# A change to a kernel

A Trainium2 kernel in raw Bass. Each change is traced through the code before it is run; then its result is given, and at the end why.

## The inputs

The reference program's inputs, by name, type and shape:

~~~text
x: float32 [1250, 1024]
src: int32 [20000]
dst: int32 [20000]
edge_type_8: int32 [20000]
L0_gnn_rms_w: float32 [1024]
L0_gnn_W_down: float32 [1024, 256]
L0_gnn_Wl: float32 [256, 256]
L0_gnn_Wr: float32 [256, 256]
L0_gnn_att: float32 [4, 64]
L0_gnn_W_up: float32 [256, 1024]
L1_gnn_W: float32 [1024, 1024]
L1_gnn_a: float32 [1, 2048]
L2_gnn_weight: float32 [8, 1024, 1024]
L2_gnn_root: float32 [1024, 1024]
L2_gnn_bias: float32 [1024]
L2_gnn_w_gate: float32 [2048, 1024]
L2_gnn_b_gate: float32 [1024]
L3_gnn_W: float32 [1024, 1024]
L3_gnn_b: float32 [1024]
~~~

## The kernel

This version passes the check below. Parts that the changes do not touch are left out, as marked.

~~~python
import concourse.bass as bass
from concourse import mybir
from contextlib import ExitStack
F32 = mybir.dt.float32
F32R = mybir.dt.float32r
F16 = mybir.dt.float16
I32 = mybir.dt.int32
ALU = mybir.AluOpType
ACT = mybir.ActivationFunctionType
AX = mybir.AxisListType
P = 128
N = 1250
D = 1024
E = 20000
NT = -(-N // P)
NP = NT * P
TAIL = N - (NT - 1) * P
KD = D // P
HALF = 512
R = 8
HID, H, DH = 256, 4, 64
HK = HID // P
# ... lines 23 to 32 left out
class Phase(ExitStack):
    def __init__(self, nc):
        super().__init__()
        self.nc, self.sems = nc, []
        self.callback(self.clear)
# ... lines 38 to 40 left out
    def clear(self):
        self.nc.clear_and_free_semaphores(self.sems)
        self.nc.all_engine_barrier()
# ... lines 44 to 46 left out
    def up(self, instruction, by=1):
# ... lines 48 to 50 left out
class LayerNormRelu:
    def __init__(self, ctx, nc, tag, ps, src_tiles=None):
        def sem(name):
            return ctx.sem(f"{tag}_{name}")
        def sb(name, shape, dt):
            return ctx.enter_context(nc.sbuf_tensor(f"{tag}_{name}", shape, dt))
        self.nc, self.ps = nc, ps
        self.h = sb("h", [P, 2, D], F32)
        self.hi = sb("hi", [P, 2, KD, P], F32R)
        self.lo = sb("lo", [P, 2, KD, P], F32R)
# ... lines 61 to 66 left out
    def turn(self, pe, ident, b):
        pe.wait_ge(self.h_ready, b + 1)
        for half in range(2):
            if b >= 2:
                pe.wait_ge(self.lo_ready, 2 * (b - 2) + half + 1)
            for k in range(4):
                last = self.nc.tensor.transpose(self.ps[2 * (b % 2) + half][:, k * P:(k + 1) * P],
                                                self.h[:, b % 2, (4 * half + k) * P:(4 * half + k + 1) * P], ident)
            last.then_inc(self.turned, 1)
    def part_hi(self, act, b):
        for half in range(2):
# ... lines 78 to 80 left out
            self.nc.scalar.activation(self.hi[:, b % 2, 4 * half:4 * half + 4, :].rearrange("p k n -> p (k n)"),
                                      self.ps[2 * (b % 2) + half][:, :], ACT.Copy).then_inc(self.hi_ready, 1)
    def part_lo(self, dve, b):
        for half in range(2):
            dve.wait_ge(self.hi_ready, 2 * b + half + 1)
            self.nc.vector.tensor_tensor(self.lo[:, b % 2, 4 * half:4 * half + 4, :].rearrange("p k n -> p (k n)"),
                                         self.ps[2 * (b % 2) + half][:, :],
                                         self.hi[:, b % 2, 4 * half:4 * half + 4, :].rearrange("p k n -> p (k n)").bitcast(F32),
                                         ALU.subtract).then_inc(self.lo_ready, 1)
    def product(self, pe, b, w_hi, w_lo, banks, width=D, w_ready=None):
        cuts = [(c, min(HALF, width - c)) for c in range(0, width, HALF)]
        for k in range(KD):
            if k % 4 == 0:
                pe.wait_ge(self.lo_ready, 2 * b + k // 4 + 1)
            if w_ready is not None and b == 0:
                pe.wait_ge(w_ready, k + 1)
            for a, w, first, end in ((self.hi, w_hi, k == 0, False), (self.hi, w_lo, False, False),
                                     (self.lo, w_hi, False, k == KD - 1)):
                for bank, (c, n) in zip(banks, cuts):
                    last = self.nc.tensor.matmul(bank[:, 0:n], a[:, b % 2, k, :], w[:, k, c:c + n],
                                                 start=first, stop=end)
        last.then_inc(self.used, 1)
        return last
# ... lines 104 to 127 left out
def act_h(nc, act, ln, X, s, b):
    if b >= 2:
        act.wait_ge(ln.turned, 2 * (b - 2) + 2)
    nc.scalar.activation(ln.h[:, b % 2, :], X[:, b, :], ACT.Relu, bias=s.shift[:, b:b + 1],
                         scale=s.rstd[:, b:b + 1]).then_inc(ln.h_ready, 1)
class Weights:
    def __init__(self, ctx, nc, tag, dram, width=D):
# ... lines 135 to 138 left out
        self.hi = ctx.enter_context(nc.sbuf_tensor(f"{tag}_hi", [P, KD, width], F32R))
        self.lo = ctx.enter_context(nc.sbuf_tensor(f"{tag}_lo", [P, KD, width], F32R))
# ... lines 141 to 148 left out
    def part_hi(self, act, k):
        act.wait_ge(self.loaded[k % 2], 16 * (k // 2 + 1))
        self.nc.scalar.activation(self.hi[:, k, :], self.stage[:, k % 2, :], ACT.Copy).then_inc(self.hi_out, 1)
    def part_lo(self, dve, k):
        dve.wait_ge(self.hi_out, k + 1)
        self.nc.vector.tensor_tensor(self.lo[:, k, :], self.stage[:, k % 2, :], self.hi[:, k, :].bitcast(F32),
                                     ALU.subtract).then_inc(self.lo_out, 1)
def row_broadcast(dram_row, width):
    return dram_row.rearrange("(a n) -> a n", a=1).to_broadcast([P, width])
def edge_phase(nc, a, t, cst, X, ps, keep, st):
    with Phase(nc) as ctx:
        def sb(name, shape, dt=F32):
            return ctx.enter_context(nc.sbuf_tensor("e_" + name, shape, dt))
        def sem(name):
            return ctx.sem("e_" + name)
        ident, tri, ones_w = cst["ident"], cst["tri"], cst["weigh"]
        ln = LayerNormRelu(ctx, nc, "n0", ps)
        st.begin(ctx, "s0")
        wd = Weights(ctx, nc, "wd", a["L0_gnn_W_down"], HID)
        rms = sb("rms", [P, KD])
        wlr = sb("wlr", [P, HK, 2 * HID])
        wlr_hi, wlr_lo = sb("wlr_hi", [P, HK, 2 * HID], F32R), sb("wlr_lo", [P, HK, 2 * HID], F32R)
        att = sb("att", [P, HID])
        zero = sb("zero", [P, 6400])
        sumsq, meansq, rroot, rrms = sb("sumsq", [P, NT]), sb("meansq", [P, NT]), sb("rroot", [P, NT]), sb("rrms", [P, NT])
        sq = sb("sq", [P, D])
        xd = sb("xd", [P, 2, HID])
        xd_hi, xd_lo = sb("xd_hi", [P, 2, HK, P], F32R), sb("xd_lo", [P, 2, HK, P], F32R)
        xlr = sb("xlr", [P, 2, 2 * HID])
        sg, sv, sw = sb("sg", [P, HID]), sb("sv", [P, HID]), sb("sw", [P, HID])
# ... lines 179 to 195 left out
        idx_d = [sb(f"idx_d{u}", [P, G], I32) for u in range(2)]
        gl = [sb(f"gl{u}", [P, G, HID]) for u in range(2)]
        gr = [sb(f"gr{u}", [P, G, HID]) for u in range(2)]
        gv = sb("gv", [P, G, HID])
        logit = sb("logit", [P, G, H])
        pay = [sb(f"pay{u}", [P, G, PAY]) for u in range(2)]
        s_x = [sem(f"x_in{i}") for i in range(NT)]
        s_w, s_edges, s_rms = sem("w_in"), sem("edges_in"), sem("rms_in")
        s_xtail = sem("x_tail_zero")
        s_zero, s_cleared = sem("zero_ready"), [sem("pairs_cleared"), sem("typed_cleared")]
        s_rms_done = sem("wd_scaled")
        s_ss, s_ms, s_rr, s_rrms = sem("sumsq"), sem("meansq"), sem("rroot"), sem("rrms")
        s_xd, s_xdT, s_xdhi, s_xdlo, s_xlmm, s_xl = (sem(n) for n in (
            "xd_ready", "xd_turned", "xd_hi", "xd_lo", "lr_done", "xlr_ready"))
        s_wl_hi, s_wl_lo = sem("wlr_hi_out"), sem("wlr_lo_out")
        s_tab, s_xa = [sem("tab0"), sem("tab1")], sem("xl_kept")
        s_chain, s_self, s_iota, s_selfidx = sem("v_chain"), sem("self_pay_ready"), sem("iota"), sem("self_idx_ready")
        s_keys = sem("keys_ready")
        s_krow, s_krow_out, s_eq, s_mult = sem("krow_turned"), sem("krow_out"), sem("eq_ready"), sem("mult_done")
        s_idx, s_gl, s_gr, s_pay = sem("idx_ready"), [sem("gl0"), sem("gl1")], [sem("gr0"), sem("gr1")], sem("pay_ready")
        s_put = sem("pairs_put")
        s_free, s_landed, s_begun = sem("gathered_read"), sem("puts_landed"), sem("gather_begun")
# ... lines 218 to 229 stand in the diff
        @block.sync
        def _(sp):
            for b in range(NT):
                rows = P if b < NT - 1 else TAIL
                if b == NT - 1:
                    sp.wait_ge(s_xtail, 1)
                sp.dma_start(X[0:rows, b, :], a["x"][b * P:b * P + rows, :]).then_inc(s_x[b], 16)
            with nc.allow_non_contiguous_dma(reason="1024 scales, one per partition and tile"):
                sp.dma_start(rms[:, :], a["L0_gnn_rms_w"].rearrange("(k p) -> p k", p=P)).then_inc(s_rms, 16)
            for j, w in enumerate(("L0_gnn_Wl", "L0_gnn_Wr")):
                sp.dma_start(wlr[:, :, j * HID:(j + 1) * HID], a[w].rearrange("(k p) n -> p k n", p=P)).then_inc(s_w, 16)
            sp.dma_start(att[:, :], row_broadcast(a["L0_gnn_att"].rearrange("h d -> (h d)"), HID)).then_inc(s_w, 16)
            wd.load(sp)
            for b in range(NT):
# ... lines 244 to 250 stand in the diff
            nc.gpsimd.iota(slot_i[:, :], pattern=[[P, G]], base=0, channel_multiplier=1).then_inc(s_iota, 1)
            pool.wait_ge(s_cleared[0], 16 * (NP * NP * PAY // (P * 6400) + 1))
            pool.wait_ge(s_selfidx, 1)
            for b in range(NT):
                pool.wait_ge(s_self, b + 1)
                pool.indirect_dma_start(out=pairs[:, :], out_offset=bass.IndirectOffsetOnAxis(ap=self_idx[:, b:b + 1], axis=0),
                                        in_=self_pay[:, b, :], in_offset=None, compute_op=ALU.add).then_inc(s_put, 16)
            pool.wait_ge(s_tab[0], 16 * NT)
            pool.wait_ge(s_tab[1], 16 * NT)
            pool.wait_ge(s_put, 16 * NT)
            nc.gpsimd.sem_inc(s_landed, 1)
            def gather(i, u):
                pool.wait_ge(s_idx, 2 * i + u + 1)
                pool.wait_ge(s_free, 2 * i + u + 1)
                nc.gpsimd.sem_inc(s_begun, 1)
                for j in range(G):
                    pool.indirect_dma_start(out=gl[u][:, j, :], out_offset=None, in_=xl_dram[:, :],
                                            in_offset=bass.IndirectOffsetOnAxis(ap=idx_s[u][:, j:j + 1], axis=0)).then_inc(s_gl[u], 16)
                    pool.indirect_dma_start(out=gr[u][:, j, :], out_offset=None, in_=xr_dram[:, :],
                                            in_offset=bass.IndirectOffsetOnAxis(ap=idx_d[u][:, j:j + 1], axis=0)).then_inc(s_gr[u], 16)
            def put(i, u):
                pool.wait_ge(s_pay, 2 * i + u + 1)
                pool.wait_ge(s_put, (2 * i + u) * 16 * G + 16 * NT)
                nc.gpsimd.sem_inc(s_landed, 1)
                for j in range(G):
                    pool.indirect_dma_start(out=pairs[:, :], out_offset=bass.IndirectOffsetOnAxis(ap=pair_idx[u][:, j:j + 1], axis=0),
                                            in_=pay[u][:, j, :], in_offset=None, compute_op=ALU.add).then_inc(s_put, 16)
            gather(0, 0)
            with pool.Fori(0, CH // 2 - 1) as i:
                gather(i, 1)
                put(i, 0)
                gather(i + 1, 0)
                put(i, 1)
            gather(CH // 2 - 1, 1)
# ... lines 285 to 308 stand in the diff
                    nc.scalar.activation(sq[:, :], ln.h[:, b % 2, :], ACT.Square, accum_out=sumsq[:, b:b + 1]).then_inc(s_ss, 1)
# ... lines 310 to 332 stand in the diff
                nc.scalar.activation(krow[q][:, :], ps[q][:, :], ACT.Copy).then_inc(s_krow_out, 1)
            nc.scalar.sem_inc(s_krow_out, 2)
            with act.Fori(0, CH) as i:
                keys_out(2 * i, 0)
                keys_out(2 * i + 1, 1)
        @block.vector
        def _(dve):
            chain = Count(s_chain)
            def link(ins):
                chain.up(ins)
                dve.wait_ge(s_chain, chain.n)
            link(nc.vector.memset(X[:, NT - 1, :], 0.0))
            nc.vector.sem_inc(s_xtail, 1)
            for tile in (src, dst, typ):
                last = nc.vector.memset(tile[:, :], 0)
            link(last)
            nc.vector.sem_inc(s_xtail, 1)
            nc.vector.memset(zero[:, :], 0.0).then_inc(s_zero, 1)
            for b in range(NT):
                dve.wait_ge(s_x[b], 16)
                st.tile(X, b, link)
            dve.wait_ge(s_rms, 16)
            for k in range(KD):
                dve.wait_ge(wd.loaded[k % 2], 16 * (k // 2 + 1))
                nc.vector.tensor_scalar(wd.stage[:, k % 2, :], wd.stage[:, k % 2, :], rms[:, k:k + 1], None, ALU.mult).then_inc(s_rms_done, 1)
                wd.part_lo(dve, k)
            dve.wait_ge(s_wl_hi, 1)
            nc.vector.tensor_tensor(wlr_lo[:, :, :], wlr[:, :, :], wlr_hi[:, :, :].bitcast(F32), ALU.subtract).then_inc(s_wl_lo, 1)
# ... lines 361 to 363 left out
            link(nc.vector.tensor_scalar(node_f[:, :], node_f[:, :], float(NP + 1), None, ALU.mult))
            nc.vector.tensor_copy(self_idx[:, :], node_f[:, :]).then_inc(s_selfidx, 1)
            link(nc.vector.tensor_copy(slot[:, :], slot_i[:, :]))
            link(nc.vector.tensor_scalar(live[:, :], slot[:, 0:1], float(EP), None, ALU.is_lt))
            link(nc.vector.tensor_scalar(spill[0][:, :], slot[:, :], float(NP * NP), None, ALU.add))
            link(nc.vector.tensor_scalar(spill[1][:, :], slot[:, :], float(R * NP * NP), None, ALU.add))
            dve.wait_ge(s_edges, 48)
            link(nc.vector.scalar_tensor_tensor(out=key[0][:, 0:EC], in0=dst[:, 0:EC], scalar=float(NP), in1=src[:, 0:EC], op0=ALU.mult, op1=ALU.add))
            link(nc.vector.scalar_tensor_tensor(out=key[1][:, 0:EC], in0=typ[:, :], scalar=float(NP), in1=src[:, 0:EC], op0=ALU.mult, op1=ALU.add))
            link(nc.vector.scalar_tensor_tensor(out=key[1][:, 0:EC], in0=key[1][:, 0:EC], scalar=float(NP), in1=dst[:, 0:EC], op0=ALU.mult, op1=ALU.add))
            for q in range(2):
                link(nc.vector.memset(key[q][:, EC:EC + G], 0.0))
                sp_all = spill[q][:, :].unsqueeze(1).to_broadcast([P, CH, G])
                k3, r3 = (v[q][:, 0:EC].rearrange("p (c g) -> p c g", g=G) for v in (key, rel))
                link(nc.vector.tensor_tensor(r3, k3, sp_all, ALU.subtract))
                link(nc.vector.tensor_scalar(rel[q][:, :], rel[q][:, :], live[:, 0:1], None, ALU.mult))
                link(nc.vector.tensor_tensor(k3, r3, sp_all, ALU.add))
                link(nc.vector.tensor_copy(kcol[q][:, :], key[q][:, 0:G]))
            nc.vector.sem_inc(s_keys, 1)
            def self_loops(c):
                dve.wait_ge(s_xl, c + 1)
                nc.vector.tensor_copy(keep_xl[:, c, :, 0:DH], xlr[:, c % 2, 0:HID].rearrange("p (h d) -> p h d", d=DH)).then_inc(s_xa, 1)
                link(nc.vector.tensor_tensor(sg[:, :], xlr[:, c % 2, 0:HID], xlr[:, c % 2, HID:2 * HID], ALU.add))
                link(nc.vector.scalar_tensor_tensor(out=sv[:, :], in0=sg[:, :], scalar=0.2, in1=sg[:, :], op0=ALU.mult, op1=ALU.max))
                link(nc.vector.tensor_tensor(sw[:, :], sv[:, :], att[:, :], ALU.mult))
# ... lines 389 to 406 stand in the diff
            before = chain.n
            nc.vector.sem_inc(s_eq, 2)
            nc.vector.sem_inc(s_free, 2)
            def chunk(i, u, at):
                steps = [0]
                def step(ins):
                    ins.then_inc(s_chain, 1)
                    steps[0] += 1
                    dve.wait_ge(s_chain, at + steps[0])
                n = 2 * i + u
                cols = bass.ds(n * G, G)
                after = bass.ds(n * G + G, G)
                nc.vector.tensor_copy(idx_s[1 - u][:, :], src[:, after])
                step(nc.vector.tensor_copy(idx_d[1 - u][:, :], dst[:, after]))
                nc.vector.sem_inc(s_idx, 1)
                for q in range(2):
                    dve.wait_ge(s_krow_out, 2 * n + q + 3)
                    dve.wait_ge(s_mult, 2 * n + q + 1)
                    for g in range(G):
                        ins = nc.vector.tensor_scalar(eq[q][:, g, :], krow[q][:, :], key[q][:, bass.ds(n * G + g, 1)], None, ALU.is_equal)
                    step(ins)
                    diagonal = eq[q][:, :, :].rearrange("p g (c e) -> p (g c) e", e=P)[:, 0:G * G:G + 1, :]
# ... lines 429 to 435 left out
                step(nc.vector.scalar_tensor_tensor(out=gv[:, :, :], in0=gl[u][:, :, :], scalar=0.2, in1=gl[u][:, :, :], op0=ALU.mult, op1=ALU.max))
                nc.vector.sem_inc(s_free, 1)
                step(nc.vector.tensor_tensor(gv[:, :, :], gv[:, :, :], att[:, :].unsqueeze(1).to_broadcast([P, G, HID]), ALU.mult))
                step(nc.vector.tensor_reduce(logit[:, :, :].rearrange("p g h -> p (g h)"), gv[:, :, :].rearrange("p g (h d) -> p (g h) d", d=DH), axis=AX.X, op=ALU.add))
                dve.wait_ge(s_landed, n + 1)
                for q in range(2):
                    dve.wait_ge(s_mult, 2 * n + q + 3)
                    m = mult[q][:, :] if q == 0 else mult8[:, cols]
                    step(nc.vector.tensor_copy(m, ps[2 + q][:, 0:G]))
                    step(nc.vector.tensor_scalar(lead[q][:, :], m, LATER, None, ALU.is_lt))
                    step(nc.vector.tensor_tensor(row_f[q][:, :], lead[q][:, :], rel[q][:, cols], ALU.mult))
                    step(nc.vector.tensor_tensor(pair_idx[u][:, :] if q == 0 else idx8[:, cols], row_f[q][:, :], spill[q][:, :], ALU.add))
                step(nc.vector.tensor_tensor(pay[u][:, :, 1:PAY], logit[:, :, :], mult[0][:, :].unsqueeze(2).to_broadcast([P, G, H]), ALU.mult))
                step(nc.vector.tensor_copy(pay[u][:, :, 0:1], mult[0][:, :].unsqueeze(2)))
                nc.vector.sem_inc(s_pay, 1)
                return steps[0]
            per = 18
            with dve.Fori(0, CH // 2) as i:
                got = chunk(i, 0, i * (2 * per) + before)
                assert got == per, got
                chunk(i, 1, i * (2 * per) + (before + per))
        @block.tensor
# ... lines 458 to 477 stand in the diff
                    for k in range(HK):
                        for x_, w_, first, end in ((xd_hi, wlr_hi, k == 0, False), (xd_hi, wlr_lo, False, False), (xd_lo, wlr_hi, False, k == HK - 1)):
                            last = nc.tensor.matmul(ps[6 + c % 2][:, :], x_[:, c % 2, k, :], w_[:, k, :], start=first, stop=end)
                    last.then_inc(s_xlmm, 1)
            pe.wait_ge(ln.lo_ready, 2 * NT)
            nc.tensor.sem_inc(s_mult, 2)
            with pe.Fori(0, CH) as i:
                pe.wait_ge(s_keys, i + 1)
                for q in range(2):
                    pe.wait_ge(s_krow_out, 2 * i + 2)
                    for g in range(G):
                        last = nc.tensor.transpose(ps[q][:, g * P:(g + 1) * P],
                                                   kcol[q][:, g:g + 1].to_broadcast([P, P]), ident[:, :])
                    last.then_inc(s_krow, 1)
                for q in range(2):
                    pe.wait_ge(s_eq, 2 * i + q + 3)
                    for j in range(G):
                        for g in range(G):
                            nc.tensor.matmul(ps[2 + q][:, j:j + 1], eq[q][:, g, j * P:(j + 1) * P],
                                             ones_w[:, (1 if g < j else 0):(2 if g < j else 1)], start=(g == 0), stop=False)
                        last = nc.tensor.matmul(ps[2 + q][:, j:j + 1], eqd[q][:, j, :], ones_w[:, 2:3], start=False, stop=True)
                    last.then_inc(s_mult, 1)
def pair_phase(nc, a, t, cst, X, ps, keep, st):
    with Phase(nc) as ctx:
        def sb(name, shape, dt=F32):
            return ctx.enter_context(nc.sbuf_tensor("p_" + name, shape, dt))
        def sem(name):
            return ctx.sem("p_" + name)
        ident = cst["ident"]
        row = [sb(f"row{u}", [P, NP, PAY]) for u in range(2)]
        cnt = [sb(f"cnt{u}", [P, NP]) for u in range(2)]
        inv, off = sb("inv", [P, NP]), sb("off", [P, NP])
        lg, pr, pc = sb("lg", [P, NP]), sb("pr", [P, 2, NP]), sb("pc", [P, 2, NP])
# ... lines 511 to 513 left out
        agg = sb("agg", [P, HID])
# ... lines 515 to 517 left out
        s_w, s_whi, s_wlo = sem("wu_in"), sem("wu_hi_out"), sem("wu_lo_out")
# ... lines 519 to 529 left out
        def _(sp):
            sp.dma_start(wu[:, :, :], a["L0_gnn_W_up"].rearrange("(k p) n -> p k n", p=P)).then_inc(s_w, 16)
            for b in range(NT):
                if b >= 2:
                    sp.wait_ge(s_row_free, b - 1)
                sp.dma_start(row[b % 2][:, :, :], rows_dram[b * P * NP:(b + 1) * P * NP, :].rearrange("(p n) w -> p n w", p=P)).then_inc(s_row[b % 2], 16)
# ... lines 536 to 543 left out
        def _(dve):
# ... lines 545 to 555 left out
            def finish(b):
# ... lines 557 to 563 left out
                nc.vector.tensor_tensor(agg_lo[:, :, :].rearrange("p k n -> p (k n)"), ps[5][:, 0:HID],
                                        agg_hi[:, :, :].rearrange("p k n -> p (k n)").bitcast(F32), ALU.subtract).then_inc(s_alo, 1)
            dve.wait_ge(s_whi, 1)
            nc.vector.tensor_tensor(wu_lo[:, :, :], wu[:, :, :], wu_hi[:, :, :].bitcast(F32), ALU.subtract).then_inc(s_wlo, 1)
# ... lines 568 to 605 left out
        def _(act):
            act.wait_ge(s_w, 16)
            nc.scalar.activation(wu_hi[:, :, :], wu[:, :, :], ACT.Copy).then_inc(s_whi, 1)
            def evac(n):
                for c, (k0, kn) in enumerate(CUTS):
# ... lines 611 to 613 left out
                    nc.scalar.activation(pT[:, n % 2, k0:k0 + kn, :].rearrange("p k n -> p (k n)"), ps[(3 * n + c) % 4][:, 0:kn * P], ACT.Copy).then_inc(s_pT, 1)
            def agg_hi_out(b):
# ... lines 616 to 618 left out
                nc.scalar.activation(agg_hi[:, :, :].rearrange("p k n -> p (k n)"), ps[5][:, 0:HID], ACT.Copy).then_inc(s_ahi, 1)
# ... lines 620 to 631 left out
        def _(pe):
            def turn_up(b):
# ... lines 634 to 636 left out
                for k in range(HK):
                    last = nc.tensor.transpose(ps[5][:, k * P:(k + 1) * P], agg[:, k * P:(k + 1) * P], ident[:, :])
# ... lines 639 to 642 left out
                for k in range(HK):
                    for x_, w_, first, end in ((agg_hi, wu_hi, k == 0, False), (agg_hi, wu_lo, False, False), (agg_lo, wu_hi, False, k == HK - 1)):
                        for n in range(2):
                            last = nc.tensor.matmul(ps[6 + n][:, :], x_[:, k, :], w_[:, k, n * HALF:(n + 1) * HALF], start=first, stop=end)
                last.then_inc(s_up, 1)
            def turn_p(n):
                pe.wait_ge(s_pc, n + 1)
                for c, (k0, kn) in enumerate(CUTS):
# ... lines 651 to 653 left out
                    for k in range(kn):
                        last = nc.tensor.transpose(ps[g % 4][:, k * P:(k + 1) * P], pc[:, n % 2, (k0 + k) * P:(k0 + k + 1) * P], ident[:, :])
# ... lines 656 to 673 left out
def product_phase(nc, a, t, cst, X, ps, st, tag, weight, finish, new_norm=True):
    with Phase(nc) as ctx:
        ln = LayerNormRelu(ctx, nc, tag, ps)
# ... lines 677 to 722 left out
        def _(pe):
            ln.turn(pe, cst["ident"][:, :], 0)
            for b in range(NT):
                if b + 1 < NT:
                    ln.turn(pe, cst["ident"][:, :], b + 1)
                if b >= 2:
                    pe.wait_ge(done, b - 1)
                ln.product(pe, b, w.hi, w.lo, [ps[4 + 2 * (b % 2)], ps[5 + 2 * (b % 2)]], w_ready=w.lo_out)
class Finish:
    def __init__(self, nc, ctx, ln, done, ps, X):
        self.nc, self.ln, self.done, self.ps, self.X = nc, ln, done, ps, X
# ... lines 734 to 750 left out
def attention_phase(nc, a, t, cst, X, ps, st, h1, al, ar):
    a_row = a["L1_gnn_a"].rearrange("a n -> (a n)")
    class F(Finish):
# ... lines 754 to 761 left out
        def scalar(self, act, b):
            act.wait_ge(self.ln.used, b + 1)
            for n in range(2):
                last = nc.scalar.activation(h1[:, b, n * HALF:(n + 1) * HALF], self.bank(b, n)[:, :], ACT.Copy)
            last.then_inc(self.done, 1)
        def vector(self, dve, b):
# ... lines 768 to 770 left out
            for j, out in enumerate((al, ar)):
                if 2 * b + j > 0:
                    dve.wait_ge(self.chain, 2 * b + j)
                nc.vector.tensor_tensor_reduce(out=self.prod[:, :], in0=h1[:, b, :], in1=self.vec[:, j * D:(j + 1) * D], scale=1.0, scalar=0.0,
# ... lines 775 to 778 left out
def neighbour_phase(nc, a, t, cst, X, ps, st, h1, al, ar, dinv, keep):
    with Phase(nc) as ctx:
        def sb(name, shape, dt=F32):
            return ctx.enter_context(nc.sbuf_tensor("q_" + name, shape, dt))
        def sem(name):
            return ctx.sem("q_" + name)
        ident, ones = cst["ident"], cst["ones"]
        p = sb("p", [P, NT, NP])
        al_row = sb("al_row", [P, NP])
        u1, u2, ex = sb("u1", [P, 2, NP]), sb("u2", [P, 2, NP]), sb("ex", [P, 2, NP])
# ... lines 789 to 796 left out
        s_agg, s_neg, s_en, s_x, s_out = sem("agg_done"), sem("neg_ready"), sem("exp_ready"), sem("x_ready"), sem("x_out")
# ... lines 798 to 800 left out
        def _(sp):
            for k in range(NT):
                sp.dma_start(p[:, k, :], t["counts"][k * P:(k + 1) * P, :]).then_inc(s_p[k // 5], 16)
            for b in range(NT):
                sp.wait_ge(s_x, b + 1)
# ... lines 806 to 818 left out
        def _(act):
            for c in range(3):
                n = min(4, NT - 4 * c)
                act.wait_ge(s_row, c + 1)
                nc.scalar.activation(al_row[:, 4 * c * P:(4 * c + n) * P], ps[c][:, 0:n * P], ACT.Copy).then_inc(s_rowout, 1)
            act.wait_ge(s_deg, 1)
            nc.scalar.activation(root[:, :], ps[3][:, 0:NT], ACT.Sqrt).then_inc(s_root, 1)
            for k in range(NT):
# ... lines 827 to 829 left out
                nc.scalar.activation(ex[:, k % 2, :], u2[:, k % 2, :], ACT.Exp, scale=-1.0).then_inc(s_ex, 1)
            for b in range(NT):
                act.wait_ge(s_neg, b + 1)
                if b >= 2:
                    act.wait_ge(s_x, b - 1)
                nc.scalar.activation(en[:, b % 2, :], neg[:, b % 2, :], ACT.Exp).then_inc(s_en, 1)
        @block.vector
        def _(dve):
# ... lines 838 to 844 left out
            for k in range(NT):
                link(nc.vector.tensor_tensor(p[:, k, k * P:(k + 1) * P], p[:, k, k * P:(k + 1) * P], ident[:, :], ALU.subtract))
# ... lines 847 to 867 left out
            def end(b):
# ... lines 869 to 871 left out
                nc.vector.scalar_tensor_tensor(out=X[:, b, :], in0=en[:, b % 2, :], scalar=-1.0, in1=X[:, b, :], op0=ALU.add, op1=ALU.add).then_inc(s_x, 1)
                dve.wait_ge(s_x, b + 1)
                st.tile(X, b, link)
            for b in range(NT):
                start(b)
                if b >= 1:
                    end(b - 1)
            end(NT - 1)
        @block.tensor
        def _(pe):
            for c in range(3):
                for k in range(min(4, NT - 4 * c)):
                    last = nc.tensor.transpose(ps[c][:, k * P:(k + 1) * P], al[:, 4 * c + k:4 * c + k + 1].to_broadcast([P, P]), ident[:, :])
# ... lines 885 to 892 left out
            for b in range(NT):
                if b >= 2:
                    pe.wait_ge(s_bank, b - 1)
                for k in range(NT):
                    if b == 0:
                        pe.wait_ge(s_pr, k + 1)
                    first, end = k == 0, k == NT - 1
                    for n in range(2):
                        nc.tensor.matmul(ps[2 * (b % 2) + n][:, :], p[:, k, b * P:(b + 1) * P], h1[:, k, n * HALF:(n + 1) * HALF], start=first, stop=end)
                    last = nc.tensor.matmul(ps[6 + b % 2][:, 0:1], p[:, k, b * P:(b + 1) * P], ones[:, 0:1], start=first, stop=end)
                last.then_inc(s_agg, 1)
def gate_x_phase(nc, a, t, cst, X, ps, st, h16):
    class F(Finish):
# ... lines 906 to 924 left out
        def gpsimd(self, pool):
            for b in range(NT):
# ... lines 927 to 929 left out
                nc.gpsimd.tensor_tensor(h16[:, 1, b, :], self.ln.h[:, b % 2, :], h16[:, 0, b, :], ALU.subtract).then_inc(self.h_lo, 1)
# ... lines 931 to 961 left out
def relation_phase(nc, a, t, cst, X, ps, h16):
    with Phase(nc) as ctx:
        def sb(name, shape, dt=F32):
            return ctx.enter_context(nc.sbuf_tensor("r_" + name, shape, dt))
# ... lines 966 to 984 left out
        table = t["typed"][0:R * NP * NP, :].rearrange("(r k p n) w -> r p k (n w)", r=R, p=P, n=NP)
# ... lines 986 to 988 left out
        def _(pool):
# ... lines 990 to 998 left out
            with pool.Fori(1, R // 2) as i:
# ... lines 1000 to 1002 left out
        def _(sp):
# ... lines 1004 to 1010 left out
            with sp.Fori(1, R) as r:
# ... lines 1012 to 1014 left out
        def _(act):
            def body(r, first):
                for c in range(NC):
                    c0, cw = DCH[c]
                    for k in range(KD):
                        g = c * KD + k
                        act.wait_ge(s_sum, r * (NC * KD) + (g + 1))
                        if not (first and c == 0) and k == 0:
                            act.wait_ge(s_mm, r * TILES + TILES * 0 + before[c])
                        nc.scalar.activation(s_hi[:, k, 0:cw], ps[g % AB][:, 0:cw], ACT.Copy).then_inc(s_shi, 1)
                        if c == 0:
                            act.wait_ge(w_in[k % 2], r * 64 + 16 * (k // 2 + 1))
                            if not first:
                                act.wait_ge(s_wfree, r * KD)
                            nc.scalar.activation(w_hi[:, k, :], stage[:, k % 2, :], ACT.Copy).then_inc(s_whi, 1)
            before = [0, 4, 8]
            body(0, True)
            with act.Fori(1, R) as r:
                body(r, False)
        @block.vector
        def _(dve):
            def body(r, first):
                for c in range(NC):
                    c0, cw = DCH[c]
                    for k in range(KD):
                        g = c * KD + k
                        dve.wait_ge(s_shi, r * (NC * KD) + (g + 1))
                        nc.vector.tensor_tensor(s_lo[:, k, 0:cw], ps[g % AB][:, 0:cw], s_hi[:, k, 0:cw].bitcast(F32), ALU.subtract).then_inc(s_slo, 1)
                        if c == 0:
                            dve.wait_ge(s_whi, r * KD + (k + 1))
                            nc.vector.tensor_tensor(w_lo[:, k, :], stage[:, k % 2, :], w_hi[:, k, :].bitcast(F32), ALU.subtract).then_inc(s_wlo, 1)
# ... lines 1046 to 1061 left out
            with dve.Fori(1, R) as r:
                body(r, False)
            dve.wait_ge(s_add, R * TILES)
        @block.tensor
        def _(pe):
            def sums(r, c, par, first):
# ... lines 1068 to 1070 left out
                for k in range(KD):
                    g = c * KD + k
                    if not (first and g < AB):
# ... lines 1074 to 1079 left out
                if not (first and c < 1):
# ... lines 1081 to 1087 left out
            def products(r, c, first):
                c0, cw = DCH[c]
                for i in range(cw // P):
                    b = c0 // P + i
                    if not (first and b < 2):
                        pe.wait_ge(s_add, r * TILES + (b - 1))
                    for k in range(KD):
# ... lines 1095 to 1098 left out
                        for x_, w_, f, e in ((s_hi, w_hi, k == 0, False), (s_hi, w_lo, False, False), (s_lo, w_hi, False, k == KD - 1)):
                            for n in range(2):
                                last = nc.tensor.matmul(ps[4 + 2 * (b % 2) + n][:, :], x_[:, k, i * P:(i + 1) * P], w_[:, k, n * HALF:(n + 1) * HALF], start=f, stop=e)
# ... lines 1102 to 1107 left out
            def body(r, par, first):
                for c in range(NC):
                    sums(r, c, par, first)
                    products(r, c, first)
            body(0, 0, True)
            body(1, 1, False)
            with pe.Fori(1, R // 2) as i:
                body(2 * i, 0, False)
                body(2 * i + 1, 1, False)
def gate_phase(nc, a, t, cst, X, ps, st):
    with Phase(nc) as ctx:
        def sb(name, shape, dt=F32):
            return ctx.enter_context(nc.sbuf_tensor("z_" + name, shape, dt))
# ... lines 1121 to 1123 left out
        hi, lo = sb("hi", [P, 2, KD, P], F32R), sb("lo", [P, 2, KD, P], F32R)
# ... lines 1125 to 1127 left out
        s_turn, s_hi, s_lo, s_mm, s_th, s_z, s_x, s_out = (sem(n) for n in (
# ... lines 1129 to 1132 left out
        def _(sp):
            w.load(sp)
            for b in range(NT):
                if b >= 2:
                    sp.wait_ge(s_x, b - 1)
                for n in ins:
                    sp.dma_start(ins[n][:, b % 2, :], t[n][b * P:(b + 1) * P, :]).then_inc(arrived[b % 2], 16)
            for b in range(NT):
                sp.wait_ge(s_x, b + 1)
# ... lines 1142 to 1144 left out
        def _(act):
            for b in range(NT):
# ... lines 1147 to 1149 left out
                for n in range(2):
# ... lines 1151 to 1155 left out
                    nc.scalar.activation(hi[:, b % 2, 4 * n:4 * n + 4, :].rearrange("p k n -> p (k n)"), ps[2 * (b % 2) + n][:, :], ACT.Copy).then_inc(s_hi, 1)
                if b >= 2:
                    act.wait_ge(s_x, b - 1)
                nc.scalar.activation(th[:, b % 2, :], X[:, b, :], ACT.Tanh).then_inc(s_th, 1)
        @block.vector
        def _(dve):
# ... lines 1162 to 1165 left out
            def lows(b):
                for n in range(2):
                    dve.wait_ge(s_hi, 2 * b + n + 1)
                    nc.vector.tensor_tensor(lo[:, b % 2, 4 * n:4 * n + 4, :].rearrange("p k n -> p (k n)"), ps[2 * (b % 2) + n][:, :],
                                            hi[:, b % 2, 4 * n:4 * n + 4, :].rearrange("p k n -> p (k n)").bitcast(F32), ALU.subtract).then_inc(s_lo, 1)
            for b in range(NT + 1):
# ... lines 1172 to 1179 left out
                if b >= 1:
# ... lines 1181 to 1185 left out
                    for n in range(2):
                        cut = slice(n * HALF, (n + 1) * HALF)
                        last = nc.vector.tensor_tensor(zx[:, cut], ps[4 + 2 * u + n][:, :], zx[:, cut], ALU.add)
# ... lines 1189 to 1192 left out
                    link(nc.vector.tensor_tensor(th[:, u, :], th[:, u, :], h2, ALU.subtract))
                    link(nc.vector.tensor_tensor(th[:, u, :], th[:, u, :], zx, ALU.mult))
                    link(nc.vector.tensor_tensor(x2, x2, h2, ALU.add))
                    nc.vector.tensor_tensor(X[:, c, :], x2, th[:, u, :], ALU.add).then_inc(s_x, 1)
                    dve.wait_ge(s_x, b)
                    st.tile(X, c, link)
        @block.tensor
        def _(pe):
            def turn(b):
                for n in range(2):
                    if b >= 2:
                        pe.wait_ge(s_lo, 2 * (b - 2) + n + 1)
                    for k in range(4):
                        last = nc.tensor.transpose(ps[2 * (b % 2) + n][:, k * P:(k + 1) * P], X[:, b, (4 * n + k) * P:(4 * n + k + 1) * P], cst["ident"][:, :])
                    last.then_inc(s_turn, 1)
            turn(0)
            for b in range(NT):
# ... lines 1210 to 1213 left out
                for k in range(KD):
# ... lines 1215 to 1218 left out
                    for x_, w_, f, e in ((hi, w.hi, k == 0, False), (hi, w.lo, False, False), (lo, w.hi, False, k == KD - 1)):
                        for n in range(2):
                            last = nc.tensor.matmul(ps[4 + 2 * (b % 2) + n][:, :], x_[:, b % 2, k, :], w_[:, k, n * HALF:(n + 1) * HALF], start=f, stop=e)
                last.then_inc(s_mm, 1)
def linear_phase(nc, a, t, cst, X, ps, st, dinv):
    with Phase(nc) as ctx:
        def sb(name, shape, dt=F32):
            return ctx.enter_context(nc.sbuf_tensor("l_" + name, shape, dt))
        def sem(name):
            return ctx.sem("l_" + name)
        ln = LayerNormRelu(ctx, nc, "l3", ps)
# ... lines 1230 to 1244 left out
        def _(act):
            st.scalar(act)
            for g in range(2 * KD):
                o, n = g // 2, g % 2
                act.wait_ge(s_turn, g + 1)
                nc.scalar.activation(w_hi[:, 4 * n:4 * n + 4, o * P:(o + 1) * P], ps[4 + g % 4][:, :].rearrange("p (k n) -> p k n", n=P), ACT.Copy).then_inc(s_hi, 1)
# ... lines 1251 to 1254 left out
        def _(dve):
            st.vector(dve)
            for g in range(2 * KD):
                o, n = g // 2, g % 2
                dve.wait_ge(s_hi, g + 1)
                nc.vector.tensor_tensor(w_lo[:, 4 * n:4 * n + 4, o * P:(o + 1) * P], ps[4 + g % 4][:, :].rearrange("p (k n) -> p k n", n=P),
                                        w_hi[:, 4 * n:4 * n + 4, o * P:(o + 1) * P].bitcast(F32), ALU.subtract).then_inc(s_lo, 1)
            dve.wait_ge(s_bias, 16)
            for b in range(NT + 1):
                if b < NT:
                    ln.part_lo(dve, b)
                if b >= 1:
                    c = b - 1
                    dve.wait_ge(ln.used, c + 1)
                    for n in range(2):
                        cut = slice(n * HALF, (n + 1) * HALF)
                        last = nc.vector.tensor_tensor(X[:, c, cut], ps[4 + 2 * (c % 2) + n][:, :], bias[:, cut], ALU.add)
# ... lines 1272 to 1276 left out
        def _(pe):
            for g in range(2 * KD):
# ... lines 1279 to 1282 left out
                for k in range(4):
                    last = nc.tensor.transpose(ps[4 + g % 4][:, k * P:(k + 1) * P], stage[:, o % 2, (4 * n + k) * P:(4 * n + k + 1) * P], cst["ident"][:, :])
                last.then_inc(s_turn, 1)
            ln.turn(pe, cst["ident"][:, :], 0)
            pe.wait_ge(s_lo, 2 * KD)
            for b in range(NT):
                if b + 1 < NT:
                    ln.turn(pe, cst["ident"][:, :], b + 1)
                if b >= 2:
                    pe.wait_ge(s_done, b - 1)
                ln.product(pe, b, w_hi, w_lo, [ps[4 + 2 * (b % 2)], ps[5 + 2 * (b % 2)]])
def spread_phase(nc, a, t, cst, X, ps, dinv, out):
    with Phase(nc) as ctx:
        def sb(name, shape, dt=F32):
            return ctx.enter_context(nc.sbuf_tensor("f_" + name, shape, dt))
        def sem(name):
            return ctx.sem("f_" + name)
        c = sb("c", [P, NT, NP], F32R)
# ... lines 1301 to 1304 left out
        s_x, s_mm, s_add, s_out = [sem("x_in0"), sem("x_in1")], sem("sums_done"), sem("x_added"), sem("out")
# ... lines 1306 to 1311 left out
        def _(act):
            for k in range(NT):
                nc.scalar.activation(y_hi[:, k, :], X[:, k, :], ACT.Copy).then_inc(s_hi, 1)
        @block.sync
        def _(sp):
            for b in range(NT + 1):
                if b < NT:
                    if b >= 2:
                        sp.wait_ge(s_out, 16 * (b - 1))
                    sp.dma_start(x3[:, b % 2, :], t["x3"][b * P:(b + 1) * P, :]).then_inc(s_x[b % 2], 16)
# ... lines 1322 to 1328 left out
        def _(dve):
            for k in range(NT):
                dve.wait_ge(s_hi, k + 1)
                nc.vector.tensor_tensor(y_lo[:, k, :], X[:, k, :], y_hi[:, k, :].bitcast(F32), ALU.subtract).then_inc(s_lo, 1)
            for b in range(NT):
                dve.wait_ge(s_x[b % 2], 16 * (b // 2 + 1))
                dve.wait_ge(s_mm, b + 1)
                for n in range(2):
                    cut = slice(n * HALF, (n + 1) * HALF)
                    last = nc.vector.scalar_tensor_tensor(out=x3[:, b % 2, cut], in0=ps[2 * (b % 4) + n][:, :], scalar=dinv[:, b:b + 1],
                                                          in1=x3[:, b % 2, cut], op0=ALU.mult, op1=ALU.add)
# ... lines 1340 to 1353 left out
def constants(nc, cst):
    with Phase(nc) as ctx:
# ... lines 1356 to 1358 left out
        def _(pool):
            nc.gpsimd.memset(cst["ident"][:, :], 0.0).then_inc(s_set, 1)
            nc.gpsimd.memset(cst["tri"][:, :], 1.0).then_inc(s_set, 1)
            pool.wait_ge(s_set, 2)
            nc.gpsimd.affine_select(out=cst["ident"][:, :], in_=cst["ident"][:, :], compare_op=ALU.not_equal, fill=1.0,
# ... lines 1364 to 1374 left out
def gnn_kernel(nc, a, out, stop=None):
    t = {"xl": nc.dram_tensor("t_xl", [NP, HID], F32, kind="Internal").ap(),
         "xr": nc.dram_tensor("t_xr", [NP, HID], F32, kind="Internal").ap(),
         "pairs": nc.dram_tensor("t_pairs", [NP * NP + CE, PAY], F32, kind="Internal").ap(),
         "typed": nc.dram_tensor("t_typed", [R * NP * NP + CE, 1], F32, kind="Internal").ap(),
         "counts": nc.dram_tensor("t_counts", [NP, NP], F32, kind="Internal").ap()}
    for n in ("x2", "x3", "h2", "zx"):
        t[n] = nc.dram_tensor("t_" + n, [NP, D], F32, kind="Internal").ap()
    with Phase(nc) as ctx:
        def sb(name, shape, dt=F32):
            return ctx.enter_context(nc.sbuf_tensor(name, shape, dt))
        ps = [ctx.enter_context(nc.psum_tensor(f"bank{i}", [P, HALF], F32)) for i in range(8)]
        cst = {"ident": sb("ident", [P, P]), "tri": sb("tri", [P, P], F16), "weigh": sb("weigh", [P, 4], F16),
# ... lines 1388 to 1393 left out
        with ExitStack() as part:
            def keep_sb(name, shape, dt=F32):
                return part.enter_context(nc.sbuf_tensor(name, shape, dt))
# ... lines 1397 to 1428 left out
~~~

## The check

Each version is built for the chip and then run in the instruction-level simulator with its race detector on. The run must end, and the outputs must be finite and agree with the reference within bounds. A version can fail by a data race, a semaphore race, a deadlock, NaN or inf, wrong values, a read of memory that it has not written, or a refusal by the build. The simulator fills memory that was never written with NaN and refuses most reads of bytes that still belong to an earlier tile.

## Change 1, to the kernel above

~~~diff
--- before.py
+++ after.py
@@ -218,12 +218,14 @@
         xl_dram, xr_dram, pairs, typed = t["xl"], t["xr"], t["pairs"], t["typed"]
         keep_xl, mult8, idx8 = keep["xl"], keep["mult8"], keep["idx8"]
         n_zero = [(pairs, NP * NP * PAY), (typed, R * NP * NP)]
-        def clear(eng, q):
+        def clear(eng, q, n=6400, pace=None):
             tab, size = n_zero[q]
             w = tab.shape[1]
-            flat = tab[0:size // w, :].rearrange("a b -> (a b)").rearrange("(c p n) -> c p n", p=P, n=6400)
+            flat = tab[0:size // w, :].rearrange("a b -> (a b)").rearrange("(c p n) -> c p n", p=P, n=n)
             for c in range(flat.shape[0]):
-                eng.dma_start(flat[c], zero[:, :]).then_inc(s_cleared[q], 16)
+                if pace:
+                    pace(c)
+                eng.dma_start(flat[c], zero[:, 0:n]).then_inc(s_cleared[q], 16)
             eng.dma_start(tab[size // w:size // w + CE, :].rearrange("(p n) w -> p (n w)", p=P),
                           zero[:, 0:CE * w // P]).then_inc(s_cleared[q], 16)
         block = ctx.enter_context(nc.Block())
@@ -244,7 +246,7 @@
                 sp.wait_ge(s_xl, b + 1)
                 sp.dma_start(xl_dram[b * P:(b + 1) * P, :], xlr[:, b % 2, 0:HID]).then_inc(s_tab[b % 2], 16)
                 sp.dma_start(xr_dram[b * P:(b + 1) * P, :], xlr[:, b % 2, HID:2 * HID]).then_inc(s_tab[b % 2], 16)
-            clear(sp, 1)
+            clear(sp, 1, 3200, lambda c: sp.wait_ge(s_pay, c + 1))
         @block.gpsimd
         def _(pool):
             nc.gpsimd.iota(node_i[:, :], pattern=[[P, NT]], base=0, channel_multiplier=1).then_inc(s_iota, 1)
@@ -285,24 +287,25 @@
             put(CH // 2 - 1, 0)
             put(CH // 2 - 1, 1)
             pool.wait_ge(s_put, CH * G * 16 + 16 * NT)
-            pool.wait_ge(s_cleared[1], 16 * (R * NP * NP // (P * 6400) + 1))
+            pool.wait_ge(s_cleared[1], 16 * (R * NP * NP // (P * 3200) + 1))
         @block.scalar
         def _(act):
             for name, tile in (("src", src), ("dst", dst), ("edge_type_8", typ)):
                 act.wait_ge(s_xtail, 2)
                 act.dma_start(tile[0:EP, 0:EC], a[name].rearrange("(p c) -> p c", c=EC)).then_inc(s_edges, 16)
-            act.wait_ge(s_zero, 1)
-            act.wait_ge(s_x[NT - 1], 16)
-            act.wait_ge(s_w, 48)
-            clear(act, 0)
             act.wait_ge(s_rms, 16)
             for k in range(KD):
                 act.wait_ge(s_rms_done, k + 1)
                 nc.scalar.activation(wd.hi[:, k, :], wd.stage[:, k % 2, :], ACT.Copy).then_inc(wd.hi_out, 1)
+            act.wait_ge(s_x[NT - 1], 16)
             act.wait_ge(s_w, 48)
+            act.wait_ge(s_zero, 1)
+            clear(act, 0)
             nc.scalar.activation(wlr_hi[:, :, :], wlr[:, :, :], ACT.Copy).then_inc(s_wl_hi, 1)
             st.scalar(act)
-            for b in range(NT + 1):
+            def cut(b):
+                return slice(HID * (b % 2), HID * (b % 2) + HID)
+            for b in range(NT + 3):
                 if b < NT:
                     act_h(nc, act, ln, X, st, b)
                     act.wait_ge(ln.h_ready, b + 1)
@@ -310,23 +313,27 @@
                     ln.part_hi(act, b)
                     act.wait_ge(s_ms, b + 1)
                     nc.scalar.activation(rroot[:, b:b + 1], meansq[:, b:b + 1], ACT.Sqrt).then_inc(s_rr, 1)
-                if b >= 1:
-                    c = b - 1
+                if 0 <= b - 2 < NT:
+                    c = b - 2
                     act.wait_ge(ln.used, c + 1)
                     act.wait_ge(s_rrms, c + 1)
                     if c >= 2:
                         act.wait_ge(s_xdT, c - 1)
-                    nc.scalar.activation(xd[:, c % 2, :], ps[4][:, 0:HID], ACT.Copy, scale=rrms[:, c:c + 1]).then_inc(s_xd, 1)
-                    act.wait_ge(s_xdT, c + 1)
-                    if c >= 2:
-                        act.wait_ge(s_xlmm, c - 1)
-                    nc.scalar.activation(xd_hi[:, c % 2, :, :].rearrange("p k n -> p (k n)"), ps[5][:, 0:HID], ACT.Copy).then_inc(s_xdhi, 1)
+                    nc.scalar.activation(xd[:, c % 2, :], ps[4][:, cut(c)], ACT.Copy, scale=rrms[:, c:c + 1]).then_inc(s_xd, 1)
+                if 0 <= b - 3 < NT:
+                    c = b - 3
                     act.wait_ge(s_xlmm, c + 1)
                     if c >= 2:
                         act.wait_ge(s_tab[c % 2], 32 * (c // 2))
                         act.wait_ge(s_self, c - 1)
                         act.wait_ge(s_xa, c - 1)
                     nc.scalar.activation(xlr[:, c % 2, :], ps[6 + c % 2][:, :], ACT.Copy).then_inc(s_xl, 1)
+                if 0 <= b - 2 < NT:
+                    c = b - 2
+                    act.wait_ge(s_xdT, c + 1)
+                    if c >= 2:
+                        act.wait_ge(s_xlmm, c - 1)
+                    nc.scalar.activation(xd_hi[:, c % 2, :, :].rearrange("p k n -> p (k n)"), ps[5][:, cut(c)], ACT.Copy).then_inc(s_xdhi, 1)
             def keys_out(n, q):
                 act.wait_ge(s_krow, n + 1)
                 act.wait_ge(s_eq, n + 1)
@@ -389,18 +396,20 @@
                 nc.vector.tensor_reduce(self_pay[:, c, 1:PAY], sw[:, :].rearrange("p (h d) -> p h d", d=DH), axis=AX.X, op=ALU.add).then_inc(s_self, 1)
             link(nc.vector.memset(keep_xl[:, :, :, DH:DH + 2], 1.0))
             link(nc.vector.memset(self_pay[:, :, 0:1], 1.0))
-            for b in range(NT + 1):
+            for b in range(NT + 3):
                 if b < NT:
                     ln.part_lo(dve, b)
                     dve.wait_ge(s_ss, b + 1)
                     nc.vector.tensor_scalar(meansq[:, b:b + 1], sumsq[:, b:b + 1], 1.0 / D, 1e-6, ALU.mult, ALU.add).then_inc(s_ms, 1)
                     dve.wait_ge(s_rr, b + 1)
                     nc.vector.reciprocal(rrms[:, b:b + 1], rroot[:, b:b + 1]).then_inc(s_rrms, 1)
-                if b >= 1:
-                    dve.wait_ge(s_xdhi, b)
-                    nc.vector.tensor_tensor(xd_lo[:, (b - 1) % 2, :, :].rearrange("p k n -> p (k n)"), ps[5][:, 0:HID],
-                                            xd_hi[:, (b - 1) % 2, :, :].rearrange("p k n -> p (k n)").bitcast(F32), ALU.subtract).then_inc(s_xdlo, 1)
-                    self_loops(b - 1)
+                if 0 <= b - 2 < NT:
+                    c = b - 2
+                    dve.wait_ge(s_xdhi, c + 1)
+                    nc.vector.tensor_tensor(xd_lo[:, c % 2, :, :].rearrange("p k n -> p (k n)"), ps[5][:, HID * (c % 2):HID * (c % 2) + HID],
+                                            xd_hi[:, c % 2, :, :].rearrange("p k n -> p (k n)").bitcast(F32), ALU.subtract).then_inc(s_xdlo, 1)
+                if 0 <= b - 3 < NT:
+                    self_loops(b - 3)
             nc.vector.tensor_copy(idx_s[0][:, :], src[:, 0:G])
             link(nc.vector.tensor_copy(idx_d[0][:, :], dst[:, 0:G]))
             nc.vector.sem_inc(s_idx, 1)
@@ -458,20 +467,25 @@
         def _(pe):
             pe.wait_ge(wd.lo_out, KD)
             pe.wait_ge(s_wl_lo, 1)
-            for b in range(NT + 1):
+            for b in range(NT + 3):
                 if b < NT:
                     ln.turn(pe, ident[:, :], b)
-                    if b >= 1:
-                        pe.wait_ge(s_xd, b)
-                    ln.product(pe, b, wd.hi, wd.lo, [ps[4]], HID)
-                if b >= 1:
+                if 0 <= b - 1 < NT:
                     c = b - 1
+                    if c >= 2:
+                        pe.wait_ge(s_xd, c - 1)
+                    ln.product(pe, c, wd.hi, wd.lo, [ps[4][:, HID * (c % 2):HID * (c % 2) + HID]], HID)
+                if 0 <= b - 2 < NT:
+                    c = b - 2
                     pe.wait_ge(s_xd, c + 1)
-                    if c >= 1:
-                        pe.wait_ge(s_xdlo, c)
+                    if c >= 2:
+                        pe.wait_ge(s_xdlo, c - 1)
                     for k in range(HK):
-                        last = nc.tensor.transpose(ps[5][:, k * P:(k + 1) * P], xd[:, c % 2, k * P:(k + 1) * P], ident[:, :])
+                        o = HID * (c % 2) + k * P
+                        last = nc.tensor.transpose(ps[5][:, o:o + P], xd[:, c % 2, k * P:(k + 1) * P], ident[:, :])
                     last.then_inc(s_xdT, 1)
+                if 0 <= b - 3 < NT:
+                    c = b - 3
                     pe.wait_ge(s_xdlo, c + 1)
                     if c >= 2:
                         pe.wait_ge(s_xl, c - 1)
~~~

### Trace

1. The hunks, in order.
 - `clear` gains `n` and `pace`, and its chunk DMAs read `zero[:, 0:n]`.
 - SP: the typed clear uses 3200 columns and is paced by `s_pay`.
 - Pool: the final wait on `s_cleared[1]` is rescaled.
 - ACT prologue: the waits on `s_zero`, `s_x[NT-1]`, `s_w` and `clear(act, 0)` move behind the `wd.hi` loop.
 - ACT loop: `NT + 3` trips. xd is read from a half of `ps[4]` at lag 2, `xlr` is written at lag 3, and `xd_hi` reads a half of `ps[5]` at lag 2.
 - DVE loop: `xd_lo` at lag 2, `self_loops` at lag 3.
 - PE loop: product at lag 1 into a half of `ps[4]`, transposes at lag 2 into a half of `ps[5]`, matmul at lag 3 into `ps[6 + c % 2]`.

2. Typed clear counts. NT = 10 and NP = 1280. R·NP·NP = 13,107,200, and P·3200 = 409,600, so there are 32 chunks plus one tail DMA. That makes 33·16 = 528 increments, and the pool waits for 16·(32+1) = 528. For pairs the default n is kept, so `16 * (NP * NP * PAY // (P * 6400) + 1)` still fits its loop. The counts agree.

3. Can `pace` starve? It needs `s_pay` up to 32, and `s_pay` rises once per chunk, CH in all. The definition of CH is left out. Four 128-column groups fit `ps[q]`, which suggests G = 4, and 20000 edges in at most 128 rows need at least 157 columns, thus about 40 chunks. 32 fits. No chunk needs the typed clear: pool waits for `s_cleared[1]` only after its last put. No cycle is seen.

4. Is `zero` written before SP reads it? SP first passes `s_xl`, which ACT raises only after its own `act.wait_ge(s_zero, 1)`. That wait now stands before `clear(act, 0)` and still before the loop. It is ordered. The tail DMA reads columns inside the 6400 that were set.

5. ACT prologue. `s_rms_done` comes from DVE after the x tiles and `wd.loaded`, and neither needs the pairs clear. DVE's `part_lo(k)` needs `hi_out` k+1, which ACT supplies in the same trip. `s_wl_hi` follows `s_w` ≥ 48, whose three DMAs SP issues ahead of `wd.load`. The zero memset is issued on DVE before all of this. Nothing blocks, and the first read of `wlr` still has its wait.

6. Does the pipeline deadlock? Trip b = 5.
 - PE: turn(5), product(4) after `s_xd` ≥ 3, transposes(3) after `s_xd` ≥ 4 and `s_xdlo` ≥ 2, matmul(2) after `s_xdlo` ≥ 3 and `s_xl` ≥ 1.
 - ACT: h(5), hi(5), sqrt(5), xd(3), xlr(2), xd_hi(3).
 - DVE: lo(5), reciprocal(5), xd_lo(3), self_loops(2).
 xd(3) gives `s_xd` = 4, which frees transposes(3). `s_xdlo` = 3 comes from xd_lo(2) in DVE trip 4. matmul(2) frees xlr(2), and then xd_hi(3) needs `s_xdT` ≥ 4, already issued on PE ahead of that matmul. DVE's xd_lo(3) needs only xd_hi(3). The cycle is open.

7. First and last trips. At b = 0 turn and hi/lo(0) run. At b = 1 product(0) runs without an xd wait. At b = 2 xd(0) and transposes(0) run, and at b = 3 matmul(0). At b = 10 come product(9), transposes(8), matmul(7); at b = 11 transposes(9), matmul(8); at b = 12 matmul(9). Totals reach 10 for `s_xd`, `s_xdT`, `s_xlmm` and `s_xl`. `s_tab[c % 2]` ≥ 32·(c//2) matches two DMAs of 16 for each earlier tile of that parity.

8. Buffer reuse by bytes. Product(c) overwrites the half of tile c-2 after `s_xd` ≥ c-1, which means tile c-2 has been read. Transposes(c) wait for `s_xdlo` ≥ c-1, which covers both the ACT and DVE readers of tile c-2. `xd[c % 2]` waits for transposes(c-2), and `xd_hi` for matmul(c-2); `xd_lo` follows through `s_xdhi`. By bytes everything is ordered. Product's `start` clears the written bits of the bank, but the neighbouring half holds a finished sum, whose data the Trainium skill's PSUM page says is kept. Values are not harmed.

9. Can PE and ACT be in bank 4 together? Both halves, columns 0:256 and 256:512 of fp32, lie in the single 2 KiB bank `ps[4]`, on all 128 partitions. Take b = 5. ACT reads tile 3 with `ps[4][:, cut(c)]`, c = 3, columns 256:512, once `ln.used` ≥ 4. PE finished product(3) in trip 4, then issues turn(5) and product(4), which writes columns 0:256 of the same bank. Product(4) waits for `lo_ready` up to 10 and `pe.wait_ge(s_xd, 3)`, that is, ACT's read of tile 2 only. The read of tile 3 raises `s_xd` to 4, for which product(4) does not wait.

10. Does another chain order them? turn(5) needs `h_ready` 6, which ACT raises before it reaches xd(3). In the other direction ACT's read needs `used` ≥ 4, not 5. After h(5), ACT still does the square, hi(5), the wait on `s_ms` 6 and the square root, while PE runs the 24 matmuls of product(4) after turn(5). Neither direction is closed. The removed line `pe.wait_ge(s_xd, b)` waited for every earlier tile before each product, and it was what kept PE out of the bank.

11. What does this overlap mean? The Trainium skill's PSUM page says a TensorE write and a ScalarE read in one bank and one 32-partition quadrant raise `PSUM_COLLISION`, disjoint columns included. The quadrants here are the same.

12. Bank 5 has the same shape. At the tail, transposes(8) on PE wait for `s_xdlo` ≥ 7 (tile 6) and `s_xd` ≥ 9, while DVE may still read tile 7 for xd_lo(7). In trips below NT, `s_ms` happens to order them, since DVE raises it after the earlier xd_lo; for b = 10 no such wait exists. This is a second exposed place.

13. Weighing. The counts, DMA sizes, progress and byte-level reuse all hold. What stands out is the unordered use of bank 4 by PE and ACT in the middle trips, with bank 5 at the tail as a lesser case. Wrong values or a hang have no support. The forecast is a bank conflict reported as a race; the remaining doubt is whether the detector counts disjoint columns of one bank.

Verdict before the run: it fails with a data race (chance of passing: 27 in 100).

### Result

The version failed with a data race.

~~~text
PsumBankConflict: PSUM bank conflict (core 0): Activation READ(bank4) and the earlier PE WRITE(bank4) both use PSUM bank 4, partitions 0-31, and nothing orders them: the earlier instruction is PE instruction #72 and engine Activation is only synchronized with PE instructions through #48.
Prior Instruction I-1522 :  PE Matmult out=[dt.float32@bank4_set+256:[[512, 128], [1, 256]]] in=[dt.float32r@wd_hi_set+1792:[[2048, 128], [1, 256]], dt.float32r@n0_lo_set+1920:[[2048, 128], [1, 128]]] start_tensor_calc=False stop_tensor_calc=True tile_size=(128, 128) tile_position=(0, 0)  update:S[n0_used]++1
Current Instruction I-545 : ACT Activation wait:S[e_rrms]>=1 out=[dt.float32@e_xd_set:[[512, 128], [1, 256]]] in=[dt.float32@bank4_set:[[512, 128], [1, 256]], 0, dt.float32@e_rrms_set:[[10, 128], [1, 1]], 0] func=ActivationFunctionType.Copy  update:S[e_xd_ready]++1
~~~

## Trying a fix

Step 9 found it, at c = 3; the message shows c = 0. PE #72 ends product(1), writing `bank4_set+256`; ACT reads `bank4_set` for xd(0), synchronized only through #48, the end of turn(2). Step 12's bank 5 has the same slip and is mended too.

~~~diff
--- before.py
+++ after.py
@@ -473,12 +473,12 @@
                 if 0 <= b - 1 < NT:
                     c = b - 1
-                    if c >= 2:
-                        pe.wait_ge(s_xd, c - 1)
+                    if c >= 1:
+                        pe.wait_ge(s_xd, c)
                     ln.product(pe, c, wd.hi, wd.lo, [ps[4][:, HID * (c % 2):HID * (c % 2) + HID]], HID)
                 if 0 <= b - 2 < NT:
                     c = b - 2
                     pe.wait_ge(s_xd, c + 1)
-                    if c >= 2:
-                        pe.wait_ge(s_xdlo, c - 1)
+                    if c >= 1:
+                        pe.wait_ge(s_xdlo, c)
                     for k in range(HK):
                         o = HID * (c % 2) + k * P
~~~

Product(c) now follows ACT's read of tile c-1, and transposes(c) follow DVE's, so each bank has one user at a time. The new risk is a deadlock. In PE trip b the waits need xd(b-2), which ACT reaches with product(b-2) and turn(b) issued, and xd_lo(b-3), which needs only earlier PE trips. No cycle appears; left-out waits and a fault hidden in the later chunk loop leave some doubt. Chance of passing: 87 in 100.

The patched version passed the check.

The pass bears out the bank 4 cause and shows no deadlock; nothing was run on a chip. The patch cures the fault and keeps the new lags. It gives up product(c) overlapping the read of tile c-1, so the split into halves no longer lets PE write ahead. No run reported bank 5 or tested its hunk alone; on the printed lines, transposes(9) against xd_lo(8) were exposed too, and that hunk orders them.

## Why change 1 failed

The deciding rule is in the message and on the Trainium skill's PSUM page: access is guarded by bank and quadrant, not by bytes. Before the change, `pe.wait_ge(s_xd, b)` held each product until the preceding tile had been read, and `pe.wait_ge(s_xdlo, c)` did the same for the transposes. If the two overlap in time, that page says, a chip's read can return wrong data; not run on a chip here.

The trace in hindsight. Steps 9 to 11 decided it and hold; the reported pair came already at product(1) against the read of tile 0. Step 7's first trips leave out product(1) at b = 2, the trip where that pair meets.

Step 3 took G = 4 and about 40 chunks as inference, since CH and G are left out; the patched version's run ended, so the paced clear did not starve. The failed run settles step 13's doubt: the detector does count disjoint columns of one bank.

Step 12's bank 5 exposure, transposes(8) against xd_lo(7), holds on the printed lines and was not reported.

To carry over. When a change relaxes a wait or lets two engines use one PSUM bank, even in disjoint columns, check from the first trips to the tail that something orders every two accesses by different engines to the same bank and 32-partition quadrant, two reads included. Accesses in different banks, or in different quadrants of one bank, need no order for this rule.
